# A change to a kernel

A Trainium2 kernel in raw Bass. Each change is traced through the code before it is run; then its result is given, and at the end why.

## The inputs

From the reference program:

~~~python
kernel_name = 'mk_flamingo_gated_d4_seqx_r8_a27d3c'
~~~

The reference program's inputs, by name, type and shape:

~~~text
x: float32 [32, 128, 128]
ctx_1024: float32 [32, 128, 128]
mask_BxSxS2_ff0: float32 [32, 128, 128]
mask_BxS2_ik0: int32 [32, 128]
g_xattn: float32 [4]
g_ffn: float32 [4]
L0_xattn_wq: float32 [128, 128]
L0_xattn_bq: float32 [128]
L0_xattn_wk: float32 [128, 128]
L0_xattn_bk: float32 [128]
L0_xattn_wv: float32 [128, 128]
L0_xattn_bv: float32 [128]
L0_xattn_wo: float32 [128, 128]
L0_xattn_bo: float32 [128]
L0_ffn_w1: float32 [512, 128]
L0_ffn_w2: float32 [128, 512]
L1_ffn_w_gate: float32 [512, 128]
L1_ffn_w_up: float32 [512, 128]
L1_ffn_w_down: float32 [128, 512]
L2_xattn_w_q: float32 [128, 128]
L2_xattn_w_kv: float32 [128, 16]
L2_xattn_w_concat: float32 [128, 128]
L2_ffn_switch_w: float32 [128, 8]
L2_ffn_switch_b: float32 [8]
L2_ffn_w1: float32 [8, 128, 512]
L2_ffn_b1: float32 [8, 512]
L2_ffn_w2: float32 [8, 512, 128]
L2_ffn_b2: float32 [8, 128]
L3_xattn_WQ: float32 [128, 128]
L3_xattn_WK: float32 [128, 128]
L3_xattn_WV: float32 [128, 128]
L3_xattn_WO: float32 [128, 128]
L3_ffn_W_exp: float32 [128, 512]
L3_ffn_b_exp: float32 [512]
L3_ffn_up_weights: float32 [9, 256, 2, 2]
L3_ffn_up_bias: float32 [512]
L3_ffn_down_weights: float32 [9, 256, 2, 2]
L3_ffn_W_con: float32 [512, 128]
L3_ffn_b_con: float32 [128]
L3_ffn_down_bias: float32 [128]
~~~

## The kernel

This version passes the check below. Parts that the changes do not touch are left out, as marked.

~~~python
from contextlib import ExitStack
import concourse.bass as bass
from concourse import mybir
ALU = mybir.AluOpType
ACT = mybir.ActivationFunctionType
AX = mybir.AxisListType
F32 = mybir.dt.float32
BF16 = mybir.dt.bfloat16
F16 = mybir.dt.float16
I32 = mybir.dt.int32
P = 128
NT = 32
NH, DH = 16, 8
NG, HG = 4, 4
NPART = 3
HR = 32
QT = 4
NQ = NT // QT
NP = NT // 2
HID = 512
# ... lines 21 to 23 left out
NT_PART = NT // PARTS
# ... lines 25 to 27 left out
RW = P + 1
# ... lines 29 to 36 left out
ROUTE_RING = 16
# ... lines 38 to 44 left out
SCORE_SCALE = DH ** -0.5
# ... lines 46 to 48 left out
ORDER = ["L0", "F0", "L1", "F1", "L2", "F2", "L3", "F3"]
def gated_layers(nc, A, out, q_scratch, v_scratch, o_scratch, slot_in, slot_out):
    phases = ORDER[:ORDER.index(LAST_PHASE) + 1]
    ctx = ExitStack()
    with ctx:
# ... lines 54 to 58 left out
        bank = [bank_pair[i // 2][:, i % 2, :] for i in range(8)]
        x = sb("x", [P, NT * P])
        context = sb("context", [P, NT * P])
        contextT = sb("contextT", [P, NT * P])
        k_one = sb("k_one", [P, 2, HG, QT * P])
        shared = k_one[:, :, :, :].rearrange("p b i f -> p (b i f)")
# ... lines 65 to 72 left out
        ident_bf = sb("ident_bf", [P, P], BF16)
        ident_half = sb("ident_half", [P, P], F16)
        ones = sb("ones", [P, P])
# ... lines 76 to 81 stand in the diff
        l0_T = sb("l0_T", [P, 4, P])
        bq_row = sb("bq_row", [P, P])
        bv_row = sb("bv_row", [P, P])
# ... lines 85 to 96 left out
        l2_wkv = sb("l2_wkv", [P, 2, P])
# ... lines 98 to 106 left out
        weight_ring = context[:, 0:WEIGHT_RING * (HID + BW)].rearrange("p (n f) -> p n f", f=HID + BW)
# ... lines 108 to 113 left out
        returned = (k_one[:, 0, :, :].rearrange("p i f -> p (i f)"), context[:, 0:NT_PART * P])
        keep_home = [ap.rearrange("r (t b c) -> r t b c", b=HG, c=HR)
# ... lines 116 to 124 left out
        ident_blocks = sb("ident_blocks", [P, HR])
        ident_blocks_bf = sb("ident_blocks_bf", [P, HR], BF16)
# ... lines 127 to 141 left out
        q_one = sb("q_one", [P, 2, HG, QT * P])
        mask_f = q_one[0:NT, 0, 0:2, :].rearrange("t i f -> t (i f)")
        column_no = probs_space[:, 0:HG * P].rearrange("p (b k) -> p b k", k=P)
        slot_hid = probs_space[:, 2 * HID:4 * HID].rearrange("p (b f) -> p b f", b=2)
# ... lines 146 to 151 stand in the diff
        hid2 = hid_space[:, 2 * HID:4 * HID].rearrange("p (b f) -> p b f", b=2)
        xn_ahead = q_one[:, 1, 0:2, :].rearrange("p n (j d) -> p n j d", d=P)
        xnT_ahead = q_one[:, 1, 2:4, :]
# ... lines 155 to 157 left out
        head_of = sb("head_of", [P, NH])
        one_head = sb("one_head", [P, HG])
        max_row = sb("max_row", [P, HG])
        VALS = 2 * QT
        VW = 32
        vals = sb("vals", [P, VALS, NH, VW])
        o_heads_space = sb("o_heads", [P, 4 * P])
        nmax = sb("nmax", [P, 2, 2, NH])
# ... lines 166 to 169 left out
        o_inv = sb("o_inv", [P, NH])
# ... lines 171 to 178 left out
        bit_gate = q_one[:, 1, 0:2, :].rearrange("p n f -> p (n f)").rearrange("p (n f) -> p n f", f=HID)
# ... lines 180 to 182 left out
        at = ROUTE_RING * RW
        ring = late[:, 0:at].rearrange("p (n d) -> p n d", d=RW)
        off_max = sb("off_max", [P, NT, NE])
        logits = late[:, at:at + 2 * QT * NE].rearrange("p (b t e) -> p b t e", b=2, e=NE)
        route_a = late[:, at + 64:at + 96].rearrange("p (t e) -> p t e", e=NE)
        ranks = late[:, at + 96:at + 224].rearrange("p (b n t e) -> p b n t e", b=2, n=2, e=NE)
        starts = late[:, at + 224:at + 224 + (QT + 1) * NE].rearrange("p (t e) -> p t e", e=NE)
        dest = late[:, at + 264:at + 328].rearrange("p (b t e) -> p b t e", b=2, e=NE)
        quad_m = late[:, at + 328:at + 332]
        at += 344
        slot_of, slot_w = (late[0:1, at + i * NS_PART * (NE - 1):at + (i + 1) * NS_PART * (NE - 1)]
# ... lines 194 to 202 left out
        earlier = sb("earlier", [P, P], BF16)
        slot_space = q_one[:, 1, :, :].rearrange("p i f -> p (i f)")
# ... lines 205 to 235 left out
        def S(name):
            name = shared_name(name)[0]
            if name not in s:
                s[name] = sem(name)
            return s[name]
# ... lines 241 to 247 left out
        def live(u, n=NT):
            return not isinstance(u, int) or 0 <= u < n
# ... lines 250 to 258 left out
        def tile_of(buf, t):
            return buf[:, bass.ds(t * P, P)]
        def column(buf, t):
            return buf[:, bass.ds(t, 1)]
        def over_blocks(ap, n):
            return ap.unsqueeze(1).broadcast_to([ap.shape[0], n, ap.shape[1]])
        ATT = {"L0": dict(number=0, gate=0, lag=5), "L2": dict(number=1, gate=2, lag=2),
               "L3": dict(number=2, gate=3, lag=2)}
        SPLIT_BY_POOL = ("L0", "L3")
        X_LEAD = 10
        NORMS = {"F0": 0, "L1": NT, "F1": 2 * NT, "L2": 3 * NT, "L3": 4 * NT, "F3": 5 * NT}
# ... lines 270 to 278 left out
        def first_of(quad_no):
            return quad_no % (NQ // PARTS) == 0
# ... lines 281 to 286 left out
        def iterations(layer):
            return range(-1 - PROJECT if layer == "L0" else -X_LEAD, NT + (R_ROW - QT + 1 if layer == "L2" else ATT[layer]["lag"]))
        def quad_done(t, after):
            return (t - after) // QT if (t - after) % QT == 0 and 0 <= (t - after) // QT < NQ else None
        def quad(t, lead):
            return (t + lead) // QT if (t + lead) % QT == 0 and 0 <= t + lead < NT else None
        def past(eng, name, n):
            if n > 0:
                eng.wait_ge(S(name), n)
        def xt_bank(layer, u):
            return bank[5 if layer == "F0" and u < 3 else 6]
        def rows_in(slot):
            way, n = slot % WAYS, slot // WAYS
            return (f"q_out_slot_in{way}" if way < 2 else f"st_v_slot_in{way - 2}"), 16 * (NQ // 2 + n)
        def weights_in(slot):
            way, n = slot % WAYS, slot // WAYS
            return ((f"L0_oo_slot_w{way}", 16 * (NT // 2 + n)) if way < 2 else
                    (f"L0_v_slot_w{way - 2}", 16 * (NQ // 2 + n)))
        def rows_out(slot):
            return f"G_back{slot % OUT_RING}", 16 * (slot // OUT_RING)
        def bit_pairs(layer):
# ... lines 308 to 313 stand in the diff
        def _(sp):
            tok = "b s d -> s b d"
            def layer0_weight(i, name):
                sp.dma_start(l0_nat[:, i, :], A[name]).then_inc(S("w_l0"), 16)
            def chunk_load(c):
# ... lines 319 to 326 left out
                sp.dma_start(context[:, columns].rearrange("p (b d) -> p b d", d=P),
# ... lines 328 to 331 left out
            def row(name):
                return A[name].unsqueeze(0).broadcast_to([P, A[name].shape[0]])
            def later_weights():
                sp.dma_start(l2_wq[:, :], A["L2_xattn_w_q"]).then_inc(S("w_att"), 16)
                for i in range(2):
                    sp.dma_start(l2_wkv[:, i, :].rearrange("p (h d) -> p h d", d=DH),
                                 A["L2_xattn_w_kv"][:, i * DH:(i + 1) * DH].unsqueeze(1).broadcast_to([P, NH, DH])
# ... lines 339 to 348 left out
                sp.dma_start(up_row[:, :], A["L3_ffn_up_bias"].unsqueeze(0)).then_inc(S("w_f3"), 16)
                sp.dma_start(mask_nat[:, :], A["mask_BxS2_ik0"]).then_inc(S("keep_in"), 16)
            def l0_rows():
                for t in iterations("L0"):
                    u = t - 2
                    if live(u):
                        wait(sp, "t_on", u + 1)
                        sp.dma_start(o_scratch[u].rearrange("h i d -> i h d"),
                                     o_tok[:, u % 2, :].rearrange("i (h d) -> i h d", d=DH)
# ... lines 358 to 369 left out
                    if c is not None:
                        past(sp, "t_xt", c - 1)
                        sp.wait_ge(S(f"q_out_slot_in{c % 2}"), 16 * (c // 2 + 1))
                        sp.dma_start(row_quads[c % 2].rearrange("i j (h d) -> i (j h) d", d=DH),
# ... lines 374 to 376 left out
                    if c is not None:
                        past(sp, "t_pv", 2 * (QT * c - QT))
                        sp.wait_ge(S(f"st_v_slot_in{c % 2}"), 16 * (c // 2 + 1))
                        sp.dma_start(vals[:, c % 2 * QT:c % 2 * QT + QT, :, 0:DH].rearrange("k j h d -> k (j h) d"),
# ... lines 381 to 465 left out
            def store(t, p):
                u = t - 1
                if live(u):
                    wait(sp, done, u + 1 + before)
                    sp.dma_start(out[bass.ds(u, 1)].rearrange("u s d -> (u s) d"),
                                 tile_of(x, u)).then_inc(S("stored"), 16)
# ... lines 472 to 474 left out
        def _(pool):
# ... lines 476 to 517 left out
            def norm_of(first, n, keep_scale=False):
                at, mean2, diff2 = slice(first, first + n), twice_mean[:, 0:n], spread[:, 0:n]
# ... lines 520 to 540 left out
            pool.wait_ge(S("a_xn"), NQ)
# ... lines 542 to 599 left out
            def down_begins():
                for i in range(2):
                    pool.wait_ge(S(f"q_out_slot_in{i}"), 16 * NQ // 2)
# ... lines 603 to 656 left out
            def rounded_F1(stats_before):
                pairs, steps = bit_pairs("F1"), NP + 2
# ... lines 659 to 686 left out
            if "F2" in phases:
# ... lines 688 to 722 left out
                for s_no in range(NS):
# ... lines 724 to 731 left out
                    elif s_no == 5:
                        scatter(NQ - 2)
                    elif s_no == 7:
                        rows_of_quad(NQ - 1)
                    elif s_no == 9:
                        scatter(NQ - 1)
                    elif s_no == 11:
                        pool.wait_ge(S("t_pv"), 2 * 2 * NT)
                        pool.iota(column_no, [[-HR, HG], [1, P]], base=0, channel_multiplier=0,
# ... lines 741 to 754 left out
        def _(act):
            def row(name):
                return A[name].unsqueeze(0).broadcast_to([P, A[name].shape[0]])
# ... lines 758 to 765 left out
            def project(c):
                n = c + 1
                if live(n, NQ):
                    act.wait_ge(S("a_norm"), chunk_of(n) + 1)
                    past(act, "a_xt", n - 1)
                    for j in range(QT):
                        u = QT * n + j
                        m = act.activation(xn_ahead[:, n % 2, j, :], tile_of(x, u), ACT.Identity,
                                           bias=shift[:, u:u + 1], scale=rstd[:, u:u + 1])
                    m.then_inc(S("a_xn"), 1)
                if live(c, NQ):
                    act.wait_ge(S("a_xt"), c + 1)
                    past(act, "a_qp", 2 * (c - 1))
                    act.activation(xnT_ahead[:, c % 2, :], bank[c % 2], ACT.Copy).then_inc(S("a_xe"), 1)
                    if c < NQ // 2:
                        act.activation(contextT[:, QT * P * c:QT * P * (c + 1)], bank[2 + c % 2], ACT.Copy
                                       ).then_inc(S("a_ctxT"), 1)
            def attention(layer):
                number, own, lag = ATT[layer]["number"], layer != "L0", ATT[layer]["lag"]
                tiles, quads = number * NT, number * NQ
                own_quads = quads - NQ
                if not own:
                    act.wait_ge(S("one_head"), 1)
                def quad_bank(c):
                    return bank[2] if layer == "L2" and c == 0 else bank[5]
                def exponentials(u, g):
                    act.wait_ge(S("t_s2"), 2 * (tiles + u) + g + 1)
                    past(act, "t_pv", 2 * (tiles + u - 1) + g + 1)
                    act.activation(probs[:, 2 * g:2 * g + 2, :, :].rearrange("k g i q -> k (g i q)"),
                                   bank_pair[1][:, :, :].rearrange("k g f -> k (g f)"),
                                   ACT.Exp).then_inc(S("t_ex"), 1)
                def one_head_keys(c, i):
                    if i == 0:
# ... lines 799 to 806 stand in the diff
                    act.wait_ge(S("t_qa"), quads + c + 1)
                    act.activation(q_one[:, c % 2, i, :], q_all[:, c % 2, :], ACT.Copy, scale=one_head[:, i:i + 1]
                                   ).then_inc(S("t_q23" if i >= 2 else "t_q01"), 1)
                def iteration(t):
                    c = quad(t, 5)
                    if c is not None:
                        past(act, "t_s1", 2 * (tiles + QT * (c - 1)))
                        act.wait_ge(S("t_qp" if own else "t_xt"), (own_quads if own else 0) + c + 1)
# ... lines 815 to 833 stand in the diff
                        one_head_keys(quad(t, 3), 2)
                    if live(t):
                        exponentials(t, 0)
                    u = t - 1
                    if live(u):
                        act.wait_ge(S("t_pv"), 2 * (tiles + u) + 2)
                        past(act, "t_ut", tiles + u - 1)
                        act.activation(o_heads[:, u % 2, :], bank[4][:, 0:2 * P], ACT.Copy).then_inc(S("t_ue"), 1)
                    u, w = t - lag, t - R_XT
                    if layer == "L2" and live(w):
                        act.wait_ge(S("R_xt"), w + 1)
                    if live(u):
                        act.wait_ge(S("t_ot"), tiles + u + 1)
                        past(act, "t_yp", tiles + u - 1)
                        act.activation(oT[:, u % 2, :], bank[7][:, 0:P], ACT.Copy).then_inc(S("t_oe"), 1)
                    if layer == "L2" and live(w):
                        past(act, "R_lp", w - 1)
                        act.activation(xnT[:, w % 2, :], bank[7][:, 2 * P:3 * P], ACT.Copy).then_inc(S("R_xe"), 1)
                    c = quad(t, 6)
                    if own and c is not None:
                        act.wait_ge(S("t_xt"), quads + c + 1)
                        past(act, "t_qp", own_quads + c)
                        act.activation(xnT_quad[:, :], quad_bank(c), ACT.Copy).then_inc(S("t_xe"), 1)
                    u = t + X_LEAD
                    if own and live(u):
                        past(act, "t_xt", quads + u // QT)
                        act.wait_ge(S("norms"), NORMS[layer] + u + 1)
                        act.activation(xn_quad[:, u % QT, :], x[:, u * P:(u + 1) * P], ACT.Identity,
                                       bias=shift[:, u:u + 1], scale=rstd[:, u:u + 1]).then_inc(S("t_xn"), 1)
                    if quad(t, 4) is not None and (own or t > -3):
                        one_head_keys(quad(t, 4), 1)
                    if quad(t, 3) is not None and (own or t > -3):
                        one_head_keys(quad(t, 3), 3)
                    if layer in SPLIT_BY_POOL and quad(t, 2) is not None:
                        one_head_queries(quad(t, 2), 0)
                    if quad(t, 2) is not None:
                        one_head_queries(quad(t, 2), 2)
                    if layer in SPLIT_BY_POOL and quad(t, 1) is not None:
                        one_head_queries(quad(t, 1), 1)
                    if quad(t, 1) is not None:
# ... lines 874 to 876 left out
                    if not own:
                        project(t + PROJECT)
                return iteration
# ... lines 880 to 885 stand in the diff
                            act.wait_ge(S("bit_hp"), 2 * (pairs + u) + r + 1)
                            if gated:
                                past(act, "bit_hm", 2 * (u - 1) + r + 1)
                                g = act.activation(bit_gate[:, r, :], bank[2 * r], ACT.Silu,
                                                   scale=small[:, u % 2, 12 + r:13 + r])
                            else:
                                past(act, "bit_ht", pairs + u - 1)
                                g = act.activation(bit_hid[:, 2 * (u % 2) + r, :], bank[2 * (u % 2) + r], ACT.Gelu,
                                                   scale=small[:, u % 2, 12 + r:13 + r])
                            g.then_inc(S("bit_ge"), 1)
                    u = j + 5
                    if live(u, NP):
                        past(act, "bit_qx", pairs + u - 1)
                        act.wait_ge(S("norms"), NORMS[layer] + 2 * u + 2)
                        for n in (2 * u, 2 * u + 1):
                            m = act.activation(xn_quad[:, n % 4, :], tile_of(x, n), ACT.Identity,
                                               bias=shift[:, n:n + 1], scale=rstd[:, n:n + 1])
                        m.then_inc(S("bit_xn"), 1)
                    u = j + 4
                    if live(u, NP):
                        act.wait_ge(S("bit_xt"), pairs + u + 1)
# ... lines 907 to 912 stand in the diff
                        past(act, "bit_yp", pairs + v - 1)
                        act.activation(bit_hidT[:, v % 2, :], bank[4 + v % 2].bitcast(F16)[:, 0:2 * HID], ACT.Copy,
                                       bias=-HALF_ZERO).then_inc(S("bit_he"), 1)
                    if next_iteration is not None and j in SCALAR_BETWEEN:
                        if j == min(SCALAR_BETWEEN):
                            act.wait_ge(S("bit_qx"), 2 * NP)
# ... lines 919 to 922 left out
            iteration = attention("L0")
            for t in iterations("L0"):
# ... lines 925 to 927 left out
                if "F0" in phases and t > NT:
                    bit_ffn("F0", False, range(t - NT - 6, t - NT - 5) if t < NT + 4 else range(-2, NP))
            if "L1" in phases:
                load_table(ACT.Exp)
                def l1(t, p):
                    if live(t + 3):
                        wait(act, "L1_xt", t + 4)
                        wait(act, "L1_sp", t + 2)
                        act.activation(xnT[:, 1 - p, :], bank[1 - p][:, 0:P], ACT.Copy).then_inc(S("L1_xe"), 1)
# ... lines 937 to 943 left out
                    if live(t):
                        wait(act, "L1_tp", t + 1)
                        wait(act, "L1_pv", t - 1)
                        act.activation(oT[:, p, :], bank[4 + p][:, 0:P], ACT.Copy).then_inc(S("L1_te"), 1)
                each_tile(act, l1, lead=3)
            if "F1" in phases:
                iteration = attention("L2")
                load_table(ACT.Silu)
                bit_ffn("F1", True, range(-5, NP), iteration)
                load_table(ACT.Exp)
            if "L2" in phases:
                for t in range(-2, NT + 2):
                    iteration(t)
            if "F2" in phases:
                last_iteration = attention("L3")
                def routing_weights(part):
                    at = slice(part * NT_PART, (part + 1) * NT_PART)
                    act.wait_ge(S("R_hot"), (part + 1) * NQ // PARTS)
                    act.activation(off_max[:, at, :], off_max[:, at, :], ACT.Exp).then_inc(S("R_exp"), 1)
                routing_weights(0)
                load_table(ACT.Gelu_apprx_tanh)
                act.wait_ge(S("t_pv"), 2 * 2 * NT)
                for t in range(-2, NS):
# ... lines 967 to 970 left out
                    if live(t + 2, NS):
                        act.wait_ge(S("G_xt"), t + 3)
                        past(act, "G_hp", t + 1)
                        act.activation(slot_xT[:, t % 2, :], bank[2 + t % 2][:, 0:P], ACT.Copy
# ... lines 975 to 991 left out
            if "F3" in phases:
                def f3(t, p):
                    if live(t + 2):
                        wait(act, "F3_xt", t + 3)
                        wait(act, "F3_hp", t + 1)
                        act.activation(xnT[:, p, :], bank[4 + p][:, 0:P], ACT.Copy).then_inc(S("F3_xe"), 1)
# ... lines 998 to 1008 left out
        def _(pe):
            pe.wait_ge(S("pool_set"), SET_IDENT)
            def fill_wait(n, b=7):
                for _ in range(n):
                    pe.matmul(bank[b], ones_bf[:, :], over_blocks(ones_bf[:, :], HG), start=True, stop=True)
# ... lines 1014 to 1017 left out
            def project(c):
                n = c + 1
                if live(n, NQ):
# ... lines 1021 to 1026 left out
                    for j in range(QT):
                        m = pe.transpose(bank[2 + n % 2][:, j * P:(j + 1) * P], tile_of(context, QT * n + j), ident[:, :])
                    m.then_inc(S("a_xt"), 1)
                if live(c, NQ):
# ... lines 1031 to 1038 left out
                    for j in range(QT):
                        m = pe.matmul(bank[7][:, j * P:(j + 1) * P], tile_of(contextT, QT * c + j),
                                      l0_T[:, 2, :], start=True, stop=True)
                    m.then_inc(S("a_qp"), 1)
                if c == 0:
                    for j in range(QT):
                        m = pe.matmul(bank[6][:, j * P:(j + 1) * P], tile_of(contextT, j), l0_T[:, 1, :],
                                      start=True, stop=True)
                    m.then_inc(S("t_kp"), 1)
            def attention(layer):
                number, own = ATT[layer]["number"], layer != "L0"
                lag, masked = ATT[layer]["lag"], layer == "L3"
                tiles, quads = number * NT, number * NQ
                own_tiles, own_quads = tiles - NT, quads - NQ
# ... lines 1053 to 1056 left out
                def quad_bank(c):
                    return bank[2] if layer == "L2" and c == 0 else bank[5]
                wq, wk, wv, wo = {
                    "L0": (None, l0_T[:, 1, :], None, l0_T[:, 3, :]),
                    "L2": (l2_wq[:, :], l2_wkv[:, 0, :], l2_wkv[:, 1, :], l2_wo[:, :]),
                    "L3": (l3_wq[:, :], l3_wkv[:, 0, :], l3_wkv[:, 1, :], l3_wo[:, :])}[layer]
                def group(buf, u, g):
# ... lines 1064 to 1069 stand in the diff
                        pe.wait_ge(S("t_q01"), 2 * (quads + u // QT + 1))
                        past(pe, "t_ex", 2 * (tiles + u) + g)
                    if live(v):
                        pe.wait_ge(S("t_qa"), quads + v // QT + 1)
                        pe.wait_ge(S("t_k1"), HG * (quads + v // QT + 1))
                        past(pe, "t_mx", 2 * (tiles + v) + (1 - f))
                    if masked:
                        for b in range(HG):
                            at = slice(HR * b, HR * b + HR)
                            for s in range(2):
                                if live(u):
                                    rows = slice(HR * (2 * g + s), HR * (2 * g + s) + HR)
                                    pe.matmul(bank[2 + s].rearrange("k (i q) -> k i q", i=HG)[:, :, at],
                                              future_rep[rows, b, :], over_blocks(keep_rep(rows, u, b), HG),
                                              start=b == 0, stop=False)
                                if live(v):
                                    rows = slice(HR * (2 * f + s), HR * (2 * f + s) + HR)
                                    pe.matmul(bank[s].rearrange("q (i k) -> q i k", i=HG)[:, :, at],
                                              past_rep[rows, b, :], over_blocks(ident_blocks_bf[rows, :], HG),
# ... lines 1089 to 1095 stand in the diff
                                          start=not masked, stop=True)
                            if s == 1:
                                m.then_inc(S("t_s1"), 1)
                    if live(v) and not live(u) and v < 2:
                        fill_wait(3 + 2 * (v == 1 and f == 0), 3)
                    if live(u):
                        pe.wait_ge(S("t_nm"), tiles + u + 1)
                        for s in range(2):
                            first = HR * (2 * g + s)
# ... lines 1105 to 1108 left out
                        if 2 * u + g < 2:
                            fill_wait(3)
                def weighted_values(u, g):
                    pe.wait_ge(S("t_ex"), 2 * (tiles + u) + g + 1)
# ... lines 1113 to 1119 stand in the diff
                    for s in range(2):
                        for j in range(HG):
                            first = VW * (2 * HG * g + 2 * j + s) - VW // 2 * s
                            m = pe.matmul(bank[4][32 * j:32 * j + 32, g * P:(g + 1) * P], v[:, first:first + VW],
                                          probs[:, 2 * g + j // 2, j % 2 * 2 + s, :], start=(g == 0 and s == 0), stop=(g == 1 and s == 1))
                    m.then_inc(S("t_pv"), 1)
                def done(n):
                    return tiles + max(0, min(n, NT))
                def iteration(t):
                    u, w = t - lag, t - R_XT
# ... lines 1130 to 1135 stand in the diff
                        pe.wait_ge(S("stats"), NT * 5)
                    if masked and t == -2:
                        pe.wait_ge(S("masks"), 1)
                        pe.wait_ge(S("G_ge"), NS)
                        pe.wait_ge(S("G_yo"), NS)
                    if not own and t == -2:
                        pe.wait_ge(S("a_qv"), 2 * NQ)
# ... lines 1143 to 1147 left out
                    if layer == "L2":
# ... lines 1149 to 1169 left out
                    if not own and t == CON_AT:
                        pe.wait_ge(S("w_con"), 16)
                        pe.wait_ge(S("t_kn"), quads + (t + 4) // QT + 1)
# ... lines 1173 to 1176 left out
                        pe.wait_ge(S("con_T"), 1)
                    c = quad(t, 6)
# ... lines 1179 to 1194 stand in the diff
                                      start=True, stop=True).then_inc(S("t_kp"), 1)
                        else:
                            pe.wait_ge(S("a_ctxT"), c + 1)
                            for j in range(QT):
                                m = pe.matmul(bank[5][:, j * P:(j + 1) * P], tile_of(contextT, QT * c + j), wk,
                                              start=True, stop=True)
                            m.then_inc(S("t_kp"), 1)
# ... lines 1202 to 1228 left out
                    if layer == "L2" and c is not None:
# ... lines 1230 to 1234 left out
                    c = quad(t, 6)
                    if own and c is not None:
# ... lines 1237 to 1250 stand in the diff
            def quantised_weights(layer, gated):
                for i in (0, 1, 2):
                    if i == 1 and not gated:
# ... lines 1254 to 1256 left out
                    for c in range(NC):
                        m = pe.transpose(bank[i][:, :].bitcast(BF16)[:, c * P:(c + 1) * P],
                                         quant_bf[:, i, c * P:(c + 1) * P] if gated else
                                         quant_bf0[:, i // 2, c * P:(c + 1) * P], ident_bf[:, :])
                    m.then_inc(S("wqT"), 1)
                pe.wait_ge(S("wqT_out"), 2 if not gated else 5)
            def bit_ffn(layer, gated, steps, next_iteration=None):
                pairs = bit_pairs(layer)
                for j in steps:
                    u = j + 3
                    if live(u, NP):
                        pe.wait_ge(S("bit_xe"), pairs + u + 1)
                        for r in range(2):
                            xT = xqT_bf[:, u % 2, r * P:(r + 1) * P]
                            if gated:
# ... lines 1272 to 1274 left out
                            else:
                                past(pe, "bit_ge", 2 * (pairs + u - 2) + r + 1)
                                m = pe.matmul(bank[2 * (u % 2) + r], xT, ffn_wT[:, 0, :], start=True, stop=True)
                            m.then_inc(S("bit_hp"), 1)
                    v = j + 1
# ... lines 1280 to 1285 stand in the diff
                                m = pe.matmul(bank[7][:, r * P:(r + 1) * P], bit_hidT[:, v % 2, at:at + P],
                                              ffn_wT[:, 2, c * P:(c + 1) * P], start=(c == 0), stop=(c == NC - 1))
                        m.then_inc(S("bit_yp"), 1)
                    u = j + 4
# ... lines 1290 to 1295 stand in the diff
                        m.then_inc(S("bit_xt"), 1)
                    v = j + 2
                    if live(v, NP):
                        pe.wait_ge(S("bit_hq"), pairs + v + 1)
                        past(pe, "bit_he", pairs + v - 1)
                        for r in range(2):
                            for c in range(NC):
                                at = r * HID + c * P
                                m = pe.transpose(bank[4 + v % 2].bitcast(F16)[:, at:at + P],
# ... lines 1305 to 1307 left out
                    if next_iteration is not None and j in TENSOR_BETWEEN:
                        for t in TENSOR_BETWEEN[j]:
                            next_iteration(t)
            iteration = attention("L0")
            for t in iterations("L0"):
# ... lines 1313 to 1316 left out
                if "F0" in phases and t > NT:
                    bit_ffn("F0", False, range(t - NT - 5, t - NT - 4) if t < NT + 4 else range(-1, NP))
            if "L1" in phases:
                def l1(t, p):
# ... lines 1321 to 1324 left out
                    if live(t + 2):
                        wait(pe, "L1_xe", t + 3)
                        wait(pe, "L1_sm", t + 1)
                        pe.matmul(bank[2 + p][:, 0:P], xnT[:, p, :], tile_of(contextT, t + 2), start=True,
# ... lines 1329 to 1333 left out
                    if live(t - 1):
                        wait(pe, "L1_te", t)
                        wait(pe, "L1_res", t - 2)
                        pe.matmul(bank[7 - p][:, 0:P], oT[:, 1 - p, :], tile_of(context, t - 1), start=True,
                                  stop=True).then_inc(S("L1_pv"), 1)
                each_tile(pe, l1, lead=3)
            if "F1" in phases:
                pe.wait_ge(S("L1_res"), NT)
                quantised_weights("F1", True)
                iteration = attention("L2")
                bit_ffn("F1", True, range(-4, NP), iteration)
            if "L2" in phases:
                for t in range(-2, NT + 2):
                    iteration(t)
                    if t >= NT:
                        pe.wait_ge(S("t_mx"), 2 * 2 * NT)
# ... lines 1350 to 1356 stand in the diff
                    if t == NS_PART:
                        pe.wait_ge(S("R_slots"), 2)
                    if 0 <= t < NS:
                        expert[t] = pe.value_load(expert_int[0:1, t:t + 1], min_val=0, max_val=NE - 1)
                def last_weights():
                    pe.wait_ge(S("mask_f"), 1)
                    pe.wait_ge(S("R_cnt"), NQ)
# ... lines 1364 to 1371 left out
                for t in range(-2, NS + 1):
# ... lines 1373 to 1378 left out
                    if t == -2:
                        fill_wait(6, 0)
# ... lines 1381 to 1411 left out
            if "L3" in phases:
                for t in range(-2, iterations("L3").stop):
                    last_iteration(t)
            if "F3" in phases:
                pe.wait_ge(S("t_mx"), 2 * 3 * NT)
                pe.wait_ge(S("bf_step"), 12 * STAGES)
                fill_wait(6)
# ... lines 1419 to 1451 left out
        def _(dve):
# ... lines 1453 to 1483 left out
            dve.sem_inc(S("one_head"), 1)
# ... lines 1485 to 1495 left out
            def project(c):
# ... lines 1497 to 1509 left out
                if c == 0:
                    dve.wait_ge(S("t_kp"), 1)
                    dve.tensor_tensor(k_all[:, 0, :].rearrange("p (j d) -> p j d", d=P),
                                      bank[6].rearrange("p (j d) -> p j d", d=P), over_blocks(bk_row[:, :], QT),
                                      ALU.add).then_inc(S("t_kn"), 1)
                    chunk_stats(3)
            def attention(layer):
                number, own = ATT[layer]["number"], layer != "L0"
                lag, gate = ATT[layer]["lag"], ATT[layer]["gate"]
                tiles, quads = number * NT, number * NQ
# ... lines 1520 to 1525 left out
                def one_head_queries(c, i):
                    if i == 0:
                        past(dve, "t_s2", 2 * (tiles + QT * (c - 1)))
                        dve.wait_ge(S("t_qa"), quads + c + 1)
# ... lines 1530 to 1533 left out
                def iteration(t):
# ... lines 1535 to 1540 left out
                    if not own and c is not None and c > 0:
                        past(dve, "t_s2", 2 * (tiles + QT * (c - 1)))
                        dve.wait_ge(S("t_kp"), quads + c + 1)
                        dve.tensor_tensor(k_all[:, c % 2, :].rearrange("p (j d) -> p j d", d=P),
                                          bank[5].rearrange("p (j d) -> p j d", d=P), over_blocks(bk_row[:, :], QT),
                                          ALU.add).then_inc(S("t_kn"), 1)
# ... lines 1547 to 1576 left out
                    if live(t - 1):
# ... lines 1578 to 1580 left out
                        dve.reciprocal(o_inv[:, :], sums[:, :, DH]).then_inc(S("t_inv"), 1)
# ... lines 1582 to 1636 left out
            def mask_rows():
# ... lines 1638 to 1640 left out
                dve.tensor_copy(mask_f[:, P:(1 + HG) * P].rearrange("t (b n j) -> t b n j", b=HG, j=HR),
                                mask_f[:, 0:P].rearrange("t (b j) -> t b j", j=HR).unsqueeze(2)
                                .broadcast_to([NT, HG, HG, HR])).then_inc(S("mask_f"), 1)
# ... lines 1644 to 1667 left out
            def bit_ffn(layer, gated, steps):
                pairs = bit_pairs(layer)
                for j in steps:
                    u, v = j + 4, j + 2
                    a, b = live(u, NP), live(v, NP)
                    top, whole, inv, scale = (small[:, j % 2, i:i + 4] for i in (0, 4, 8, 12))
                    cols = slice(0 if a else 2, 4 if b else 2)
                    if a:
                        dve.wait_ge(S("bit_xn"), pairs + u + 1)
                        s_top = step(dve.tensor_reduce(top[:, 0:2], xn_quad[:, 2 * (u % 2):2 * (u % 2) + 2, :], AX.X,
                                                       ALU.max, apply_absolute_value=True))
                    if live(j, NP):
                        dve.wait_ge(S("bit_yp"), pairs + j + 1)
# ... lines 1681 to 1684 left out
                    if b and gated:
                        past(dve, "bit_ht", pairs + v - 1)
                        for r in range(2):
                            dve.wait_ge(S("bit_ge"), 2 * (pairs + v) + r + 1)
# ... lines 1689 to 1691 left out
                    if b:
                        if gated:
                            dve.wait_ge(S("bit_hm"), 2 * v + 2)
                        else:
                            dve.wait_ge(S("bit_ge"), 2 * (pairs + v) + 2)
                        s_top = step(dve.tensor_reduce(top[:, 2:4], bit_hid[:, 2 * (v % 2):2 * (v % 2) + 2, :], AX.X,
                                                       ALU.max, apply_absolute_value=True))
                    if live(j, NP):
                        dve.wait_ge(S("bit_res"), 2 * (pairs + j) + 1)
# ... lines 1701 to 1705 left out
                    if live(j, NP):
                        dve.wait_ge(S("bit_res"), 2 * (pairs + j) + 2)
# ... lines 1708 to 1776 left out
            def slot_table(part, step):
                of_part = slice(part * NS_PART, (part + 1) * NS_PART)
                local = slot_no[0:1, 0:NS_PART]
                if step == 0:
                    dve.wait_ge(S("R_start"), (part + 1) * NQ // PARTS)
# ... lines 1782 to 1813 left out
            if "F2" in phases:
                def gates_of(part):
                    at = slice(part * NT_PART, (part + 1) * NT_PART)
# ... lines 1817 to 1848 left out
                def add_returned(first, last):
                    part = first // NT_PART
                    for t in range(first, last):
                        at = (t - part * NT_PART) * P
# ... lines 1853 to 1937 left out
~~~

## The check

Each version is built for the chip and then run in the instruction-level simulator with its race detector on. The run must end, and the outputs must be finite and agree with the reference within bounds. A version can fail by a data race, a semaphore race, a deadlock, NaN or inf, wrong values, a read of memory that it has not written, or a refusal by the build. The simulator fills memory that was never written with NaN and refuses most reads of bytes that still belong to an earlier tile.

## Change 1, to the kernel above

~~~diff
--- before.py
+++ after.py
@@ -76,6 +76,7 @@
         gates = sb("gates", [P, 8])
         loaded = sb("loaded", [P, 1])
         tgate = sb("tgate", [P, 8])
+        shared_keys = context
         probs_space = sb("probs_space", [P, NH * P])
         probs = probs_space[:, :].rearrange("k (g i q) -> k g i q", g=NG, i=HG)
         l0_nat = probs_space[:, 0:4 * P].rearrange("p (n d) -> p n d", d=P)
@@ -146,6 +147,7 @@
         slot_xT = xn[:, :, :]
         q_all = sb("q_all", [P, 2, QT * P])
         k_all = sb("k_all", [P, 2, QT * P])
+        shared_values = k_all[:, 1, 0:NT * DH]
         hid_space = q_one[:, 0, :, :].rearrange("p i f -> p (i f)")
         hid_bf_space = q_one[:, 1, :, :].rearrange("p i f -> p (i f)").bitcast(BF16)
         hid = hid_space[:, 0:2 * HID].rearrange("p (b f) -> p b f", b=2)
@@ -308,6 +310,7 @@
             return NP if layer == "F1" else 0
         def low_halves(ap):
             return ap.bitcast(F16).rearrange("p (f two) -> p two f", two=2)[:, 0, :]
+        KEYS_BEFORE = {"L0": 0, "L3": NQ + NP}
         SET_IDENT, SET_VALS = 5, 9
         block = ctx.enter_context(nc.Block())
         @block.sync
@@ -799,8 +802,9 @@
                         past(act, "t_s1", 2 * (tiles + QT * (c - 1)))
                         if layer == "L3" and c == 0:
                             act.wait_ge(S("B_res"), NT_PART)
-                        act.wait_ge(S("t_kn"), quads + c + 1)
-                    act.activation(k_one[:, c % 2, i, :], k_all[:, c % 2, :], ACT.Copy, scale=one_head[:, i:i + 1]
+                        act.wait_ge(S("t_kn"), NQ + 2 * c + 2 if layer == "L2" else KEYS_BEFORE[layer] + c + 1)
+                    keys = shared_keys[:, QT * P * c:QT * P * (c + 1)] if layer == "L2" else k_all[:, c % 2, :]
+                    act.activation(k_one[:, c % 2, i, :], keys, ACT.Copy, scale=one_head[:, i:i + 1]
                                    ).then_inc(S("t_k1"), 1)
                 def one_head_queries(c, i):
                     past(act, "t_s2", 2 * (tiles + QT * (c - 1)))
@@ -815,19 +819,25 @@
                         act.activation(q_all[:, c % 2, :], quad_bank(c), ACT.Copy, scale=SCORE_SCALE
                                        ).then_inc(S("t_qa"), 1)
                     c = quad(t, 4)
-                    if own and c is not None:
+                    if layer == "L3" and c is not None:
                         past(act, "t_s2", 2 * (tiles + QT * (c - 1)))
-                        act.wait_ge(S("t_kp"), quads + c + 1)
+                        act.wait_ge(S("t_kp"), NQ + c + 1)
                         act.activation(k_all[:, c % 2, :], quad_bank(c), ACT.Copy).then_inc(S("t_kn"), 1)
                     if not own and t == -6:
                         for i in range(HG):
                             one_head_keys(0, i)
                     c = quad(t, 2)
-                    if own and c is not None:
-                        act.wait_ge(S("t_vp"), own_quads + c + 1)
+                    if layer == "L3" and c is not None:
+                        act.wait_ge(S("t_vp"), c + 1)
                         past(act, "t_pv", 2 * (tiles + QT * (c - 1)))
                         act.activation(vals[:, c % 2 * QT:c % 2 * QT + QT, :, 0:DH].rearrange("k j h d -> k (j h) d"),
                                        quad_bank(c).rearrange("k (f d) -> k f d", d=DH), ACT.Copy).then_inc(S("t_ve"), 1)
+                    if layer == "L2" and c is not None:
+                        act.wait_ge(S("t_ve"), 1)
+                        past(act, "t_pv", 2 * (tiles + QT * (c - 1)))
+                        act.activation(vals[:, c % 2 * QT:c % 2 * QT + QT, :, 0:DH],
+                                       shared_values[:, QT * DH * c:QT * DH * (c + 1)].rearrange("k (j d) -> k j d", d=DH)
+                                       .unsqueeze(2).broadcast_to([P, QT, NH, DH]), ACT.Copy).then_inc(S("t_ve"), 1)
                     if quad(t, 4) is not None and (own or t > -3):
                         one_head_keys(quad(t, 4), 0)
                     if quad(t, 3) is not None and (own or t > -3):
@@ -880,6 +890,10 @@
             def bit_ffn(layer, gated, steps, next_iteration=None):
                 pairs = bit_pairs(layer)
                 for j in steps:
+                    if gated and live(j, NP):
+                        act.wait_ge(S("bit_yp"), pairs + j + 1)
+                        act.activation(shared_keys[:, 2 * P * j:2 * P * (j + 1)], bank[7][:, 2 * P:4 * P], ACT.Copy
+                                       ).then_inc(S("t_kn"), 1)
                     u = j + 3
                     if live(u, NP):
                         for r in range(2):
@@ -907,6 +921,9 @@
                         past(act, "bit_hp", 2 * (pairs + u - 1))
                         act.activation(xqT_bf[:, u % 2, :], xt_bank(layer, u).bitcast(F16)[:, 0:2 * P], ACT.Copy,
                                        bias=-HALF_ZERO).then_inc(S("bit_xe"), 1)
+                        if gated and u == NP - 1:
+                            act.activation(shared_values, bank[6][:, 2 * P:2 * P + NT * DH], ACT.Copy
+                                           ).then_inc(S("t_ve"), 1)
                     v = j + 2
                     if live(v, NP):
                         act.wait_ge(S("bit_ht"), pairs + v + 1)
@@ -1064,6 +1081,8 @@
                     at = slice(u % QT * P, u % QT * P + P)
                     rows = slice(HR * g, HR * g + HR)
                     return buf[rows, u // QT % 2, at] if len(buf.shape) == 3 else buf[rows, u // QT % 2, :, at]
+                def keys_of(u, g):
+                    return tile_of(shared_keys, u)[HR * g:HR * g + HR, :] if layer == "L2" else group(k_all, u, g)
                 def pair_of_scores(u, g, v, f):
                     if live(u):
                         pe.wait_ge(S("t_q23"), 2 * (quads + u // QT + 1))
@@ -1089,7 +1108,7 @@
                                               start=b == 0, stop=False)
                     for s in range(2):
                         if live(u):
-                            pe.matmul(bank[2 + s], group(k_all, u, 2 * g + s), group(q_one, u, 2 * g + s),
+                            pe.matmul(bank[2 + s], keys_of(u, 2 * g + s), group(q_one, u, 2 * g + s),
                                       start=not masked, stop=False)
                         if live(v):
                             m = pe.matmul(bank[s], group(q_all, v, 2 * f + s), group(k_one, v, 2 * f + s),
@@ -1113,7 +1132,7 @@
                     if g == 0:
                         past(pe, "t_ue", tiles + u)
                         if own:
-                            pe.wait_ge(S("t_ve"), own_quads + u // QT + 1)
+                            pe.wait_ge(S("t_ve"), 1 + own_quads + u // QT + 1)
                         else:
                             pe.wait_ge(S(f"L0_v_slot_w{u // QT % 2}"), 16 * (u // QT // 2 + 1))
                     v = vals[:, u % VALS, :, :].rearrange("k h c -> k (h c)")
@@ -1130,6 +1149,7 @@
                     routed = layer == "L2" and live(w)
                     if layer == "L2" and t == -6:
                         pe.wait_ge(S("bit_ge"), 2 * 2 * NP)
+                        pe.wait_ge(S("t_ve"), 1)
                     if layer == "L2" and t == -3:
                         pe.wait_ge(S("bit_hm"), 2 * NP)
                     if layer == "L2" and t == 0:
@@ -1179,16 +1199,20 @@
                     if c is not None:
                         if own:
                             pe.wait_ge(S("t_xn"), own_tiles + QT * (c + 1))
-                            past(pe, "t_ve", own_quads + c)
                         else:
                             pe.wait_ge(S(f"L0_q{c % 2}"), 16 * (c // 2 + 1))
-                        past(pe, "t_kn", quads + c)
+                        if layer == "L2":
+                            past(pe, "t_qa", quads + c)
+                        else:
+                            past(pe, "t_kn", KEYS_BEFORE[layer] + c)
+                        if layer == "L3":
+                            past(pe, "t_ve", 1 + own_quads + c)
                         for j in range(QT):
                             m = pe.transpose(quad_bank(c)[:, j * P:(j + 1) * P],
                                              (xn_quad if own else row_quads[c % 2])[:, j, :], ident[:, :])
                         m.then_inc(S("t_xt"), 1)
                     c = quad(t, 5)
-                    if c is not None and (own or c > 0):
+                    if c is not None and layer != "L2" and (own or c > 0):
                         pe.wait_ge(S("t_qa"), quads + c + 1)
                         if own:
                             pe.matmul(quad_bank(c), wk, contextT[:, QT * P * c:QT * P * (c + 1)],
@@ -1237,14 +1261,14 @@
                         pe.wait_ge(S("t_xe"), own_quads + c + 1)
                         pe.matmul(quad_bank(c), wq, xnT_quad[:, :], start=True, stop=True).then_inc(S("t_qp"), 1)
                     c = quad(t, 3)
-                    if own and c is not None:
-                        pe.wait_ge(S("t_kn"), quads + c + 1)
+                    if layer == "L3" and c is not None:
+                        pe.wait_ge(S("t_kn"), KEYS_BEFORE[layer] + c + 1)
                         for j in range(QT):
                             m = pe.matmul(quad_bank(c)[:, j * P:(j + 1) * P], tile_of(contextT, QT * c + j), wv,
                                           start=True, stop=True)
                         m.then_inc(S("t_vp"), 1)
-                        if layer == "L2" and c == 0:
-                            fill_wait(8, 3)
+                    if layer == "L2" and c == 0:
+                        fill_wait(8, 3)
                     if not own:
                         project(t + PROJECT)
                 return iteration
@@ -1280,6 +1304,10 @@
                     if live(v, NP):
                         pe.wait_ge(S("bit_he"), pairs + v + 1)
                         past(pe, "bit_res", 2 * (pairs + v))
+                        if gated:
+                            past(pe, "t_kn", NQ + v)
+                            pe.matmul(bank[7][:, 2 * P:4 * P], l2_wkv[:, 0, :], contextT[:, 2 * P * v:2 * P * (v + 1)],
+                                      start=True, stop=True)
                         for r in range(2):
                             for c in range(NC):
                                 at = r * HID + c * P
@@ -1290,6 +1318,10 @@
                     if live(u, NP):
                         pe.wait_ge(S("bit_qx"), pairs + u + 1)
                         past(pe, "bit_xe", pairs + u)
+                        if gated:
+                            for n in (2 * u, 2 * u + 1):
+                                pe.matmul(bank[6][:, 2 * P + n * DH:2 * P + (n + 1) * DH], tile_of(contextT, n),
+                                          l2_wkv[:, 1, 0:DH], start=True, stop=True)
                         for r in range(2):
                             m = pe.transpose(xt_bank(layer, u).bitcast(F16)[:, r * P:(r + 1) * P],
                                              low_halves(xq[:, 2 * (u % 2) + r, :]), ident_half[:, :])
@@ -1350,7 +1382,7 @@
                         fill_wait(4, 0)
             if "F2" in phases:
                 last_iteration = attention("L3")
-                pe.wait_ge(S("t_ve"), NQ)
+                pe.wait_ge(S("t_ve"), NQ + 1)
                 w2 = moe_w2[:, :, :, :].rearrange("f e c d -> f (e c d)")
                 expert = {}
                 def load_expert(t):
~~~

### Trace

1. The hunks, in order.
   - `shared_keys = context` and `shared_values = k_all[:, 1, 0:NT * DH]` are two new aliases.
   - `KEYS_BEFORE` is the base for `t_kn` counts.
   - ACT L2: keys come from `shared_keys`. The `t_kn` and `t_ve` work on quad banks stays only for L3, and `vals` is filled by a broadcast.
   - ACT F1: a copy of bank 7 columns 256:512 into `shared_keys`, and one copy of bank 6 columns 256:512 into `shared_values`.
   - PE attention: `keys_of`, the `t_ve` counts plus 1, the `t_qa` gate in L2, and no key or value matmuls in L2.
   - PE F1: key matmuls into bank 7 and value matmuls into bank 6.
   - F2 entry waits `t_ve` for `NQ + 1`.

2. `t_kn` counts, with NQ = 8 and NP = 16. L0 gives 8: one in DVE `project` at c == 0 and seven in `iteration`. F1 gives 16 on ACT, reaching 24. L2 gives none.
   - L2 key quad c needs pairs 2c and 2c+1, so `NQ + 2 * c + 2` is 10 for c = 0 and 24 for c = 7.
   - L3 base is `NQ + NP` = 24, so c = 0 waits 25. PE at c = 1 waits past 25, the bank's key reader for c = 0.
   - These agree.

3. `t_ve`, `t_kp` and `t_vp`. `t_ve`: F1 gives 1 and L2 gives 8, total 9.
   - PE L2 waits 1+0+0+1 = 2 for quad 0 and 9 for quad 7. F2 waits 9.
   - L3 waits 1+8+0+1 = 10 for quad 0. Its bank gate for c is 9+c.
   - `t_kp` has 8 from L0, so L3 waits `NQ + c + 1`. `t_vp` now starts in L3, so `c + 1` is right.

4. Bank 7 in F1. The residual outputs use columns 0:256 (r = 0, 1). The key product is [128, 256] in columns 256:512, so the bank ends exactly at 512 fp32.
   - The new matmul has start and stop set and comes before the two output groups. It clears flags while no group is open, so no partial sum is lost.
   - Overwrite: for v = 1, PE waits past `bit_res` 2*(16+1) = 34 and past `t_kn` 9, which ACT gives after reading pair 0. For v = 15 it is past `t_kn` 23, given by pair 14. PE writes are ordered behind both readers.

5. Can ACT's copy from bank 7 run beside DVE's residual reads? Both follow `bit_yp`, pairs+j+1, and nothing printed orders ACT against DVE. The Trainium skill's PSUM page says reads by two engines in one bank and quadrant collide on the chip. The bytes differ and both are reads, so this is no memory-order race. Whether the simulator's detector reports read against read is not shown. It remains a risk, not a proven failure.

6. Bank 6 in F1. `xt_bank("F1", u)` is always bank 6; F16 columns 0:256 are fp32 columns 0:128. Values take 256 + n*8, from 256 at n = 0 to 504:512 at n = 31. Later transposes clear flags in the bank, not data, by the skill's PSUM page, and no value column accumulates twice. PE writes each u after past `bit_xe` pairs+u, so ACT is not reading then. ACT reads all values at u = 15 after `bit_xt` 32, which the last transpose increments after the last value matmul. L2 on PE waits `t_ve` 1 at t == -6, before further attention work there.

7. Operands. Key matmul: weights [128, 128] and moving [128, 256] give [hd, token], the layout the old `wk` matmul gave. Value matmul: `tile_of(contextT, n)` with `l2_wkv[:, 1, 0:DH]` gives [token, 8]. The load broadcasts the same eight columns over 16 heads, so the later broadcast over `NH` gives the same values. The `vals` copy is [P, 4, 16, 8] on both sides: partition plus three dimensions, with step 0 only on the source. PE's wait for the weights is not printed; line block 1053-1056 runs in `attention("L2")` before F1's steps, and nothing is assumed beyond that.

8. Life of `shared_values`. Slot 1 of `k_all` was last read in L0. It is written at ACT j = 11, and read from t = -2 (c = 0) to t = 26 (c = 7). ACT's own read after its own write is covered by `act.wait_ge(S("t_ve"), 1)`. In L2 neither engine writes `k_all` any more. L3's write of slot 1 (c = 1) comes past `t_s2` 128, all of L2's scores.

9. Life of `shared_keys`. L1 reads `context` through `tile_of(context, t - 1)`; PE waits `L1_res` NT before F1, and ACT's first write waits `bit_yp` 17. That closes the front end. ACT's reads wait `t_kn`; PE's `keys_of` follows `t_k1` and `t_q23`, issued later by ACT.
   At the back end, `weight_ring` and `returned` share `context`, and their writers are in left-out lines. Pool's F2 loop does routing scatters at `s_no == 5` and `9` before its wait for `t_pv` 128, so expert weights may be fetched during late L2. Columns from 0 are dead early, since keys of tiles 0 to 15 are finished before the first half's slot table. Whether the ring reaches tiles still live depends on `WEIGHT_RING` and on waits that are not printed.

10. Deadlock? ACT step j now waits for PE's output of pair j, issued in PE step j-1. PE step j-1 needs `bit_he` for pair j from ACT step j-2, `t_kn` from ACT step j-1's head, and `bit_res` from DVE step j-1. First: ACT 0 waits PE -1, whose gates for v = 0 need ACT -2. Last: ACT 15 waits PE 14, which needs `t_kn` 23 from ACT 14. All point backward. PE's `t_ve` wait at t == -6 sits beside a `bit_ge` wait for 64, met at ACT step 12, after step 11 gave `t_ve`. The `SCALAR_BETWEEN` and `TENSOR_BETWEEN` positions are unseen, so the interleaving is judged no further.

11. L2 quad banks. Bank 2 (c = 0) and bank 5 (c ≥ 1) now run transpose, `t_xe`, `t_qp`, `t_qa`. The next transpose waits past `t_qa` 8+c, the last reader of the previous quad. Scores enter bank 2 only after `t_q23`, which ACT produces from `q_all` after that read. The removed gates guarded removed matmuls. `fill_wait(8, 3)` comes after the `bit_hm` wait in t == -3.

12. Weighing: counts, columns, flags and lifetimes close where printed. The riskiest new access is keys in `context` during late L2 beside the weight ring; its front is closed by ACT's `bit_yp` 17 wait, while its back rests on unseen lines. The read pair on bank 7 is second. No failure follows from the printed lines, so the forecast is a pass, with a data race as the main alternative.

Verdict before the run: it passes the check (chance of passing: 64 in 100).

### Result

The version failed with a data race.

~~~text
PsumBankConflict: PSUM bank conflict (core 0): Activation READ(bank67) and the earlier DVE READ(bank67) both use PSUM bank 7, partitions 0-31, and nothing orders them: the earlier instruction is DVE instruction #753 and engine Activation is only synchronized with DVE instructions through #750.
Prior Instruction I-19715 : DVE TensorScalarPtr out=[dt.float32@x_set+128:[[4096, 128], [1, 128]]] in=[dt.float32@bank67_set+640:[[1024, 128], [1, 128]], dt.float32@small_set+15:[[40, 128], [1, 1]], dt.float32@x_set+128:[[4096, 128], [1, 128]]] op0=AluOpType.mult reverse0=False op1=AluOpType.add reverse1=False apply_transpose=False is_tensor_scalar_addr=False is_scalar_tensor_tensor=True is_tensor_tensor_scan=False negate_second_output=False  update:S[bit_res]++1
Current Instruction I-4666 : ACT Activation wait:S[bit_yp]>=17 out=[dt.float32@context_set:[[4096, 128], [1, 256]]] in=[dt.float32@bank67_set+768:[[1024, 128], [1, 256]], 0, 1, 0] func=ActivationFunctionType.Copy  update:S[t_kn]++1
~~~

## Trying a fix

Step 5 names this pair. ACT's copy (`bit_yp` 17, pair 0) reads bank 7 unordered against DVE #753, the second residual read; ACT knows DVE only through #750. ACT must wait for both `bit_res` increments, 34; `t_kn` already orders the next pair.

~~~diff
--- before.py
+++ after.py
@@ -893,4 +893,5 @@
                     if gated and live(j, NP):
                         act.wait_ge(S("bit_yp"), pairs + j + 1)
+                        act.wait_ge(S("bit_res"), 2 * (pairs + j + 1))
                         act.activation(shared_keys[:, 2 * P * j:2 * P * (j + 1)], bank[7][:, 2 * P:4 * P], ACT.Copy
                                        ).then_inc(S("t_kn"), 1)
~~~

Each key copy now follows both residual reads of its pair, and PE's `t_kn` gate puts the next pair's reads behind the copy. DVE step j needs `bit_xn` and `bit_ge` from ACT step j-1 at the latest, so the printed waits make no cycle. The unprinted `SCALAR_BETWEEN` placement and a hidden overlap of `weight_ring` with late keys in `context` remain the main risks; a pass is still more likely. Chance of passing: 66 in 100.

The patched version passed the check.

The run confirms that waiting for `bit_res` clears the conflict and adds no deadlock there; the patched version was not run on a chip. The patch cures the fault and keeps every hunk, giving up overlap between ACT's key copy and DVE's two reads. "ACT must wait" is too strong: a wait of DVE on ACT's copy would also order the two reads, and a separate bank, if one were free, would part them. The forecast's two risks rested on left-out lines and did not show; the weight ring was not tested alone.

## Why change 1 failed

The checker's rule, shown by its message, goes by bank and partitions: two engines' accesses to one bank need an order even when both are reads of disjoint columns. Before the change the printed F1 lines had PE write bank 7, with no ACT read there. DVE's reads stand in left-out lines and are shown by the message; the printed waits on `bit_yp` and `bit_res` keep PE and DVE apart.

The fault could also show on a chip if the two reads overlap in time: the Trainium skill's PSUM page reports an error and mostly wrong data for ScalarE and VectorE reads overlapping in one bank and quadrant, disjoint columns included.

The trace in hindsight. Step 5 found the exact pair, then gave it too little weight: "The bytes differ and both are reads, so this is no memory-order race. Whether the simulator's detector reports read against read is not shown." The check's list names a data race without defining it, and the result counts this PSUM bank conflict as one; the PSUM page that the step cites includes reads against reads, so the read pair deserved to be weighed as a likely failure. What remained was whether anything orders the two, and the step had already said that nothing printed does. Step 12 then ranked this second and wrote "No failure follows from the printed lines", which is false.

Step 4 ordered only PE's writes against the two readers, never the readers against each other. Step 12's larger worry, keys in `context` beside the weight ring, is kept by the patched version and was not reported there. The counts in steps 2, 3 and 10 hold on recounting.

To carry over. When a change puts a second product in a free part of a PSUM bank, list every engine that reads or writes that bank in the same 32-partition quadrants and find the wait, or chain of waits, that orders the accesses of each two of them, even for two reads of disjoint columns. Two engines released by the same semaphore value are not ordered with each other by that wait.
